# A change to a kernel

A Trainium2 kernel in raw Bass. Each change is traced through the code before it is run; then its result is given, and at the end why.

## The inputs

From the reference program:

~~~python
kernel_name = 'mk_perceiver_d1_seqx_r8_eab2a7'
~~~

The reference program's inputs, by name, type and shape:

~~~text
x: float32 [1, 128, 512]
ctx_4096: float32 [1, 2048, 512]
L0_attn_w_qkv: float32 [6144, 512]
L0_attn_w_dense: float32 [512, 4096]
L0_ffn_W_gate: float16 [1792, 512]
L0_ffn_W_up: float16 [1792, 512]
L0_ffn_W_down: float16 [512, 1792]
~~~

## The kernel

This version passes the check below.

~~~python
from contextlib import ExitStack
import concourse.bass as bass
from concourse import mybir
ALU = mybir.AluOpType
ACT = mybir.ActivationFunctionType
AX_X = mybir.AxisListType.X
F32 = mybir.dt.float32
F32R = mybir.dt.float32r
F16 = mybir.dt.float16
BF16 = mybir.dt.bfloat16
U32 = mybir.dt.uint32
P = 128
TB = 4
RAW_SLOTS = 6
EARLY_SLOTS = 3
AHEAD = 4
WT_SLOTS = 12
TP_BANKS = 3
TURN_SLOTS = 3
TURN_LEAD = 5
LOW_SHARE = 3
ATT_SLOTS = 4
LAST_P, LAST_V = 3, 1
LEAD = 3
EPS = 1e-5
MASKED = -1e30
def plan_blocks(n_ctx, n_kv, n_q):
    blocks = [("ctx", i) for i in range(n_ctx)]
    others = [(kind, i) for i in range(n_kv) for kind in "kv"]
    assert len(others) == AHEAD
    for g in range(AHEAD):
        blocks += [others[g], ("q", g)]
    for g in range(AHEAD, n_q):
        blocks += [("dense", g - AHEAD), ("q", g)]
    return blocks + [("dense", g) for g in range(n_q - AHEAD, n_q)]
def perceiver_layer_kernel(nc: bass.Bass, x, ctx_in, w_qkv, w_dense, w_gate, w_up, w_down, out):
    _, S, D = x.shape
    SK = ctx_in.shape[1]
    HD = w_dense.shape[1]
    M = w_gate.shape[0]
    DH = 128
    KVD = (w_qkv.shape[0] - HD) // 2
    KVH = KVD // DH
    G = HD // KVD
    BW = TB * P
    assert S == P and D == BW and G == TB and SK % BW == 0 and M % (4 * 64) == 0
    SCALE = float(DH) ** -0.5
    NCTX, NKV, NQ = SK // BW, KVD // BW, HD // BW
    BLOCKS = plan_blocks(NCTX, NKV, NQ)
    NB = len(BLOCKS)
    EARLY_BLOCKS = RAW_SLOTS + EARLY_SLOTS
    NU = NB * TB
    last_unit = {k: b * TB + TB - 1 for b, k in enumerate(BLOCKS)}
    by_dve = [BLOCKS[u // TB][0] in "kvq" for u in range(NU)]
    nth = [sum(by_dve[:u]) if by_dve[u] else u - sum(by_dve[:u]) for u in range(NU)]
    tp_units = [u for u in range(NU) if not by_dve[u]]
    turned_units = [u for u in range(NU) if by_dve[u]]
    by_pool = [by_dve[u] and not (u < last_unit["dense", 0] and nth[u] % LOW_SHARE == 0) for u in range(NU)]
    nth_lo = [sum(by_pool[:u]) if by_pool[u] else u - sum(by_pool[:u]) for u in range(NU)]
    PC_IN = D // 4 // 64
    PC_DN = M // 4 // 64
    JG, JD = M // 32, D // 32
    NF = -(-PC_DN // 2)
    with ExitStack() as ctx:
        def sb(name, shape, dt=F32):
            return ctx.enter_context(nc.sbuf_tensor(name, shape, dt))
        def sem(name):
            return ctx.enter_context(nc.semaphore(name))
        raw = sb("raw", [P, RAW_SLOTS, TB, BW])
        wt_hi = sb("wt_hi", [P, WT_SLOTS, BW], F32R)
        wt_lo = sb("wt_lo", [P, WT_SLOTS, BW], F32R)
        ffn_wt = sb("ffn_wt", [P, 3, M * 2])
        turned = sb("turned", [P, TURN_SLOTS, BW])
        x_sb = sb("x_sb", [P, D])
        x1_sb = sb("x1_sb", [P, D])
        xn_sb = sb("xn_sb", [P, D])
        xT_hi = sb("xT_hi", [P, TB, P], F32R)
        xT_lo = sb("xT_lo", [P, TB, P], F32R)
        kT = sb("kT", [P, KVH, P])
        v_hi = sb("v_hi", [P, KVH, P], F32R)
        v_lo = sb("v_lo", [P, KVH, P], F32R)
        qk_sb = sb("qk_sb", [P, BW])
        qT = sb("qT", [P, G * P])
        p_sb = sb("p_sb", [P, G, P])
        pT_hi = sb("pT_hi", [P, G * P], F32R)
        pT_lo = sb("pT_lo", [P, G * P], F32R)
        aT_hi = sb("aT_hi", [P, ATT_SLOTS, G, P], F32R)
        aT_lo = sb("aT_lo", [P, ATT_SLOTS, G, P], F32R)
        ident = sb("ident", [P, P])
        ident_b = sb("ident_b", [P, P], BF16)
        mask = sb("mask", [P, G, P], BF16)
        stats = sb("stats", [P, 3, 6])
        mv = sb("mv", [P, 3, 2])
        rstd = sb("rstd", [P, 3])
        var_eps = sb("var_eps", [P, 3])
        minus_half = sb("minus_half", [P, 1])
        x_max = sb("x_max", [P, NCTX])
        x_negmax = sb("x_negmax", [P, 2])
        x_sum = sb("x_sum", [P, NCTX])
        x_tot = sb("x_tot", [P, 2])
        s_max = sb("s_max", [P, NQ, G])
        s_negmax = sb("s_negmax", [P, NQ, G])
        s_sum = sb("s_sum", [P, NQ, G])
        s_inv = sb("s_inv", [P, NQ, G])
        flat = ffn_wt[:].rearrange("p a b -> p (a b)")
        xp_sb = flat[:, 0:SK].rearrange("p (b n) -> p b n", b=NCTX)
        xpT_sb = flat[:, SK:2 * SK].rearrange("p (b n) -> p b n", b=NCTX)
        early = flat[:, 2 * SK:2 * SK + EARLY_SLOTS * TB * BW].rearrange("p (s t n) -> p s t n", s=EARLY_SLOTS, t=TB)
        def raw_slot(b):
            if b < EARLY_BLOCKS:
                return b, (raw[:, b] if b < RAW_SLOTS else early[:, b - RAW_SLOTS]), None
            s = (b - EARLY_BLOCKS) % RAW_SLOTS
            return s, raw[:, s], (b - EARLY_BLOCKS if b < EARLY_BLOCKS + RAW_SLOTS else b - RAW_SLOTS)
        def raw_count(b):
            before = raw_slot(b)[2]
            parts = 4 if by_dve[TB * b] else 0 if b == 0 else 1
            return 16 * parts + (0 if before is None else raw_count(before))
        GROW = M * 2
        area = raw[:].rearrange("p s t n -> p (s t n)")
        down_at = ((NB - 6 - EARLY_BLOCKS) % RAW_SLOTS) * TB * BW
        down_raw = area[:, down_at:down_at + GROW]
        x2_sb, out_sb = area[:, 0:D], area[:, D:2 * D]
        x3T_hi, x3T_lo = (area[:, n * D:n * D + D // 2].bitcast(F16).rearrange("p (c t) -> p c t", c=TB)
                          for n in (2, 3))
        silu_sb = [area[:, (4 + f) * D:(5 + f) * D] for f in range(NF)]
        h_sb = [area[:, (8 + f) * D:(9 + f) * D] for f in range(NF)]
        assert 12 * D <= down_at and 2 * PC_DN + 2 * NF <= 2 * WT_SLOTS and 2 * NF <= WT_SLOTS
        down_w = [wt_hi[:, k] if k < WT_SLOTS else wt_lo[:, 2 * NF + k - WT_SLOTS] for k in range(2 * PC_DN)]
        hT_hi, hT_lo = wt_lo[:, 0:NF], wt_lo[:, NF:2 * NF]
        bank = [ctx.enter_context(nc.psum_tensor(f"bank{i}", [P, BW], F32)) for i in range(8)]
        tp = bank[0:TP_BANKS]
        x_scores = bank[3:3 + NCTX]
        x_out = bank[7]
        scores, xpose, att_out, dense = bank[4:8]
        def proj_bank(n):
            return dense if n % 2 == 0 and n < 2 * NKV + AHEAD else bank[3]
        raw_landed = [sem(f"raw_landed{i}") for i in range(EARLY_BLOCKS)]
        ctx0_landed = [sem(f"ctx0_landed{c}") for c in range(TB)]
        x_landed = sem("x_landed")
        ffn_landed = [sem(f"ffn_landed{i}") for i in range(3)]
        out_stored = sem("out_stored")
        consts_ready = sem("consts_ready")
        unit_transposed = sem("unit_transposed")
        unit_turned = sem("unit_turned")
        hi_ready = sem("hi_ready")
        lo_ready = sem("lo_ready")
        turned_lo_ready = sem("turned_lo_ready")
        unit_used = sem("unit_used")
        var_ready = sem("var_ready")
        rstd_ready = sem("rstd_ready")
        norm_ready = sem("norm_ready")
        xpose_ready = sem("xpose_ready")
        normT_hi_ready = sem("normT_hi_ready")
        normT_lo_ready = sem("normT_lo_ready")
        qkT_ready = sem("qkT_ready")
        x_negmax_ready = sem("x_negmax_ready")
        x_exp_ready = sem("x_exp_ready")
        x_pT_ready = sem("x_pT_ready")
        x_pT_copied = sem("x_pT_copied")
        x_pv_done = sem("x_pv_done")
        qk_copied = sem("qk_copied")
        v_hi_ready = sem("v_hi_ready")
        v_lo_ready = sem("v_lo_ready")
        scored = sem("scored")
        negmax_ready = sem("negmax_ready")
        exp_ready = sem("exp_ready")
        inv_ready = sem("inv_ready")
        probs_ready = sem("probs_ready")
        pT_ready = sem("pT_ready")
        pT_hi_ready = sem("pT_hi_ready")
        pT_lo_ready = sem("pT_lo_ready")
        att_ready = sem("att_ready")
        aT_hi_ready = sem("aT_hi_ready")
        aT_lo_ready = sem("aT_lo_ready")
        dve_done = sem("dve_done")
        ffn_wt_ready = [sem(f"ffn_wt_ready{i}") for i in range(3)]
        gate_ready = sem("gate_ready")
        up_ready = sem("up_ready")
        silu_ready = sem("silu_ready")
        h_ready = sem("h_ready")
        hT_ready = sem("hT_ready")
        hT_hi_ready = sem("hT_hi_ready")
        down_w_ready = sem("down_w_ready")
        hT_lo_ready = sem("hT_lo_ready")
        down_done = sem("down_done")
        result_ready = sem("result_ready")
        def block_src(kind, i):
            if kind == "dense":
                return w_dense[:, i * BW:(i + 1) * BW].rearrange("(t p) n -> p t n", p=P)
            return ctx_in[0][i * BW:(i + 1) * BW].rearrange("(t p) n -> p t n", p=P)
        def wait_lo(eng, u):
            eng.wait_ge(turned_lo_ready if by_pool[u] else lo_ready, nth_lo[u] + 1)
        def quadrant_src(kind, i, q):
            rows = {"q": w_qkv[0:HD], "k": w_qkv[HD:HD + KVD], "v": w_qkv[HD + KVD:]}[kind]
            return rows[i * BW:(i + 1) * BW, q * P:(q + 1) * P].rearrange("(j b) d -> b j d", b=32)
        def wait_block_used(eng, b):
            if by_dve[TB * b]:
                eng.wait_ge(unit_turned, nth[TB * b + TB - 1] + 1)
            else:
                eng.wait_ge(unit_transposed, nth[TB * b + TB - 1] + 1)
        ffn_raw = [ffn_wt[:, 1, :], ffn_wt[:, 2, :], down_raw]
        ffn_dram = [w_gate, w_up, w_down]
        ffn_pc = [PC_IN, PC_IN, PC_DN]
        ffn_j = [JG, JG, JD]
        ffn_step_j = [512 // (32 * pc) for pc in ffn_pc]
        ffn_ops = [j // s for j, s in zip(ffn_j, ffn_step_j)]
        def ffn_view(w, part):
            return ffn_wt[:, w, :].bitcast(F16).rearrange("p (c n h) -> p c n h", c=ffn_pc[w], h=2)[part]
        PROJ = [k for k in BLOCKS if k[0] in "kvq"]
        QK = [k for k in PROJ if k[0] != "v"]
        COPY, XPOSE, SCORE, INVERSE, PROBS, VALUES = range(6)
        when = {}
        for k in PROJ:
            when[k, COPY], when[k, XPOSE] = last_unit[k] + 1, last_unit[k] + 2
            if k[0] == "q":
                before = ("q", k[1] - 1)
                if k[1] > 0:
                    when[k, XPOSE] = max(when[k, XPOSE], when[before, SCORE] + 1)
                    when[k, COPY] = max(when[k, COPY], when[before, XPOSE] + 1)
                when[k, SCORE] = when[k, XPOSE] + 3
                if k[1] > 0:
                    when[k, SCORE] = max(when[k, SCORE], when[before, PROBS])
                when[k, INVERSE] = when[k, SCORE] + 3
                due_by = last_unit["dense", k[1]] - TB + 1
                when[k, PROBS] = min(when[k, SCORE] + 7, due_by - LAST_P)
                when[k, VALUES] = min(when[k, PROBS] + 3, due_by - LAST_V)
        X_AHEAD = NCTX * TB + TURN_SLOTS
        PV_AHEAD = NCTX * TB + WT_SLOTS
        STEPS = range(NCTX * TB, NU)
        N_LN = 2
        def due(step, stage):
            return [k for k in PROJ if when.get((k, stage)) == step]
        ffn_at = {TB * (NB - 9) + n: (0, n) for n in range(ffn_ops[0])}
        ffn_at |= {TB * (NB - 6) + n: (1, n) for n in range(ffn_ops[1])}
        ffn_at |= {TB * NB - ffn_ops[2] + n: (2, n) for n in range(ffn_ops[2])}
        FFN_AT = EARLY_BLOCKS + RAW_SLOTS
        groups = [min(2, PC_DN - 2 * f) for f in range(NF)]
        gate_bank = [bank[i] for i in (0, 2, 4, 0)]
        up_bank = [bank[i] for i in (1, 3, 6, 1)]
        hT_bank = [bank[i] for i in (5, 2, 5, 2)]
        block = ctx.enter_context(nc.Block())
        @block.sync
        def _(sp):
            sp.dma_start(x_sb[:], x[0]).then_inc(x_landed, 16)
            def load_ffn(w, i):
                pc = ffn_pc[w]
                dst = ffn_raw[w].bitcast(F16).rearrange("p (j d) -> p j d", j=ffn_j[w])
                src = ffn_dram[w][:, i * pc * 64:(i + 1) * pc * 64].rearrange("(j b) d -> b j d", b=32)
                sp.dma_start(dst[32 * i:32 * i + 32], src).then_inc(ffn_landed[w], 16)
            for b, (kind, i) in enumerate(BLOCKS):
                slot, dst, old = raw_slot(b)
                if old is not None and BLOCKS[old][0] == "ctx":
                    sp.wait_ge(x_pv_done, old + 1)
                elif old is not None:
                    wait_block_used(sp, old)
                if 0 <= b - FFN_AT < 8:
                    load_ffn(*divmod(b - FFN_AT, 4))
                if b == NB - 1:
                    for past in (NB - 6, NB - 5):
                        wait_block_used(sp, past)
                    for q in range(4):
                        load_ffn(2, q)
                if by_dve[TB * b]:
                    for q in (0, 2, 1, 3):
                        part = dst[32 * q:32 * q + 32].rearrange("p t n -> p (t n)").rearrange("p (j d) -> p j d", d=P)
                        sp.dma_start(part, quadrant_src(kind, i, q)).then_inc(raw_landed[slot], 16)
                    continue
                src = block_src(kind, i)
                if b == 0:
                    for c in range(TB):
                        s = slice(c * P, (c + 1) * P)
                        sp.dma_start(dst[:, :, s], src[:, :, s]).then_inc(ctx0_landed[c], 16)
                else:
                    sp.dma_start(dst, src).then_inc(raw_landed[slot], 16)
            sp.wait_ge(result_ready, 1)
            sp.dma_start(out[0], out_sb).then_inc(out_stored, 16)
            sp.wait_ge(out_stored, 16)
        CONSTS = 7
        @block.gpsimd
        def _(pool):
            def inverse_root(k):
                pool.wait_ge(var_ready, k + 1)
                nc.gpsimd.tensor_tensor(rstd[:, k:k + 1], var_eps[:, k:k + 1], minus_half[:],
                                        ALU.pow).then_inc(rstd_ready, 1)
            nc.gpsimd.memset(minus_half[:], -0.5).then_inc(consts_ready, 1)
            nc.gpsimd.memset(ident[:], 0.0).then_inc(consts_ready, 1)
            nc.gpsimd.memset(ident_b[:], 0.0).then_inc(consts_ready, 1)
            nc.gpsimd.memset(mask[:], 0.0).then_inc(consts_ready, 1)
            pool.wait_ge(consts_ready, 4)
            for m in (ident, ident_b):
                nc.gpsimd.affine_select(out=m[:], in_=m[:], compare_op=ALU.not_equal, fill=1.0, base=0,
                                        pattern=[[-1, P]], channel_multiplier=1).then_inc(consts_ready, 1)
            nc.gpsimd.affine_select(out=mask[:], in_=mask[:], compare_op=ALU.is_ge, fill=MASKED, base=0,
                                    pattern=[[0, G], [-1, P]], channel_multiplier=1).then_inc(consts_ready, 1)
            done = [0]
            def lows_to(n):
                for u in range(done[0], min(n, NU)):
                    if by_pool[u]:
                        pool.wait_ge(hi_ready, u + 1)
                        nc.gpsimd.tensor_tensor(wt_lo[:, u % WT_SLOTS, :], turned[:, nth[u] % TURN_SLOTS, :],
                                                wt_hi[:, u % WT_SLOTS, :].bitcast(F32),
                                                ALU.subtract).then_inc(turned_lo_ready, 1)
                done[0] = max(done[0], min(n, NU))
            inverse_root(0)
            lows_to(PV_AHEAD)
            inverse_root(1)
            for step in STEPS:
                lows_to(step + LEAD + 1)
                for kind, g in due(step, INVERSE):
                    if kind != "q":
                        continue
                    pool.wait_ge(inv_ready, g + 1)
                    nc.gpsimd.tensor_tensor(p_sb[:], p_sb[:], s_inv[:, g, :].unsqueeze(2).to_broadcast([P, G, P]),
                                            ALU.mult).then_inc(probs_ready, 1)
            inverse_root(2)
        @block.tensor
        def _(pe):
            done = [0]
            def transposes_to(n):
                for u in range(done[0], min(n, NU)):
                    if by_dve[u]:
                        continue
                    b, c = divmod(u, TB)
                    slot, src, _ = raw_slot(b)
                    tp_bank = tp[nth[u] % TP_BANKS]
                    if b == 0:
                        pe.wait_ge(ctx0_landed[c], 16)
                    elif c == 0:
                        pe.wait_ge(raw_landed[slot], raw_count(b))
                    if nth[u] >= TP_BANKS:
                        wait_lo(pe, tp_units[nth[u] - TP_BANKS])
                    for t in range(TB):
                        last = nc.tensor.transpose(tp_bank[:, t * P:(t + 1) * P],
                                                   src[:, t, c * P:(c + 1) * P], ident[:])
                    last.then_inc(unit_transposed, 1)
                done[0] = max(done[0], min(n, NU))
            def transpose4(dst, tile_of, signal):
                for t in range(TB):
                    last = nc.tensor.transpose(dst[:, t * P:(t + 1) * P], tile_of(t), ident[:])
                last.then_inc(signal, 1)
            def left(n):
                kind, i = PROJ[n]
                if kind == "v":
                    pe.wait_ge(v_lo_ready, i + 1)
                else:
                    pe.wait_ge(qk_copied, QK.index(PROJ[n]) + 1)
            def product(u):
                b, c = divmod(u, TB)
                kind, i = BLOCKS[b]
                first, final = c == 0, c == TB - 1
                if kind == "dense":
                    hi, lo, dst = aT_hi[:, i % ATT_SLOTS, c, :], aT_lo[:, i % ATT_SLOTS, c, :], dense
                    first, final = first and i == 0, final and i == NQ - 1
                    if c == 0:
                        pe.wait_ge(aT_lo_ready, i + 1)
                    if first:
                        left(2 * NKV + AHEAD - 2)
                elif kind == "ctx":
                    hi, lo, dst = xT_hi[:, c, :], xT_lo[:, c, :], x_scores[i]
                    if u == 0:
                        pe.wait_ge(normT_lo_ready, 1)
                else:
                    n = PROJ.index((kind, i))
                    hi, lo, dst = xT_hi[:, c, :], xT_lo[:, c, :], proj_bank(n)
                    if c == 0 and n == 0:
                        pe.wait_ge(normT_lo_ready, 2)
                    elif c == 0 and n >= 2:
                        left(n - 1 if proj_bank(n) is proj_bank(n - 1) else n - 2)
                wait_lo(pe, u)
                w_hi, w_lo = wt_hi[:, u % WT_SLOTS, :], wt_lo[:, u % WT_SLOTS, :]
                nc.tensor.matmul(dst[:], hi, w_hi, start=first, stop=False)
                nc.tensor.matmul(dst[:], hi, w_lo, start=False, stop=False)
                nc.tensor.matmul(dst[:], lo, w_hi, start=False, stop=final).then_inc(unit_used, 1)
            pe.wait_ge(consts_ready, CONSTS)
            transposes_to(1)
            pe.wait_ge(norm_ready, 1)
            transpose4(bank[7], lambda t: xn_sb[:, t * P:(t + 1) * P], xpose_ready)
            for u in range(NCTX * TB):
                transposes_to(u + LEAD + 1)
                product(u)
            for b in range(NCTX):
                pe.wait_ge(x_exp_ready, b + 1)
                transpose4(x_scores[b], lambda t: xp_sb[:, b, t * P:(t + 1) * P], x_pT_ready)
            for b in range(NCTX):
                pe.wait_ge(x_pT_copied, b + 1)
                for t in range(TB):
                    mm = nc.tensor.matmul(x_out[:], xpT_sb[:, b, t * P:(t + 1) * P], raw[:, b, t, :],
                                          start=(b == 0 and t == 0), stop=(b == NCTX - 1 and t == TB - 1))
                mm.then_inc(x_pv_done, 1)
            pe.wait_ge(norm_ready, 2)
            transpose4(xpose, lambda t: xn_sb[:, t * P:(t + 1) * P], xpose_ready)
            transposed = {"qk": 0, "probs": 0}
            def xpose_left():
                if transposed["qk"] > 0:
                    pe.wait_ge(qkT_ready, transposed["qk"])
                if transposed["probs"] > 0:
                    pe.wait_ge(pT_lo_ready, transposed["probs"])
            def transpose_qk(j):
                pe.wait_ge(qk_copied, j + 1)
                xpose_left()
                transposed["qk"] += 1
                transpose4(xpose, lambda t: qk_sb[:, t * P:(t + 1) * P], xpose_ready)
            def score(g):
                pe.wait_ge(qkT_ready, QK.index(("q", g)) + 1)
                if g >= 1:
                    pe.wait_ge(exp_ready, G * g)
                nc.tensor.matmul(scores[:], ident_b[:], mask[:].rearrange("p g t -> p (g t)"),
                                 start=True, stop=False)
                for h in range(G):
                    s = slice(h * P, (h + 1) * P)
                    mm = nc.tensor.matmul(scores[:, s], qT[:, s], kT[:, g, :], start=False, stop=(h == G - 1))
                mm.then_inc(scored, 1)
            def transpose_probs(g):
                pe.wait_ge(probs_ready, g + 1)
                xpose_left()
                transposed["probs"] += 1
                transpose4(xpose, lambda t: p_sb[:, t, :], pT_ready)
            def values(g):
                pe.wait_ge(pT_lo_ready, g + 1)
                if g % TB == 0:
                    pe.wait_ge(v_lo_ready, g // TB + 1)
                if g >= 1:
                    pe.wait_ge(aT_lo_ready, g)
                nc.tensor.matmul(att_out[:], v_hi[:, g, :], pT_hi[:], start=True, stop=False)
                nc.tensor.matmul(att_out[:], v_hi[:, g, :], pT_lo[:], start=False, stop=False)
                nc.tensor.matmul(att_out[:], v_lo[:, g, :], pT_hi[:], start=False, stop=True).then_inc(att_ready, 1)
            for step in STEPS:
                transposes_to(step + LEAD + 1)
                for kind, i in due(step, XPOSE):
                    if kind != "v":
                        transpose_qk(QK.index((kind, i)))
                for kind, i in due(step, SCORE):
                    if kind == "q":
                        score(i)
                for kind, i in due(step, PROBS):
                    if kind == "q":
                        transpose_probs(i)
                for kind, i in due(step, VALUES):
                    if kind == "q":
                        values(i)
                product(step)
            pe.wait_ge(norm_ready, 3)
            xpose_left()
            transpose4(xpose, lambda t: xn_sb[:, t * P:(t + 1) * P], xpose_ready)
            def gate_up(f):
                n = 64 * groups[f]
                if f == 0:
                    pe.wait_ge(normT_lo_ready, 3)
                    for w in range(2):
                        pe.wait_ge(ffn_wt_ready[w], ffn_ops[w])
                if f == NF - 1:
                    pe.wait_ge(h_ready, 1)
                for w, dst, signal in ((0, gate_bank[f], gate_ready), (1, up_bank[f], up_ready)):
                    view = ffn_wt[:, w, :].bitcast(F16).rearrange("p (c i m h) -> p c i m h", c=PC_IN, i=4, h=2)
                    for c in range(TB):
                        mv_w = view[:, c // 2, :, 128 * f:128 * f + n, c % 2]
                        o = dst[:, 0:4 * n].rearrange("p (i m) -> p i m", i=4)
                        nc.tensor.matmul(o, x3T_hi[:, c, :], mv_w, start=(c == 0), stop=False)
                        mm = nc.tensor.matmul(o, x3T_lo[:, c, :], mv_w, start=False, stop=(c == TB - 1))
                    mm.then_inc(signal, 1)
            def transpose_h(f):
                pe.wait_ge(h_ready, f + 1)
                if f >= 2:
                    pe.wait_ge(hT_lo_ready, f - 1)
                for t in range(2 * groups[f]):
                    last = nc.tensor.transpose(hT_bank[f][:, t * P:(t + 1) * P], h_sb[f][:, t * P:(t + 1) * P], ident[:])
                last.then_inc(hT_ready, 1)
            def down(f):
                pe.wait_ge(hT_lo_ready, f + 1)
                for t in range(2 * groups[f]):
                    k = 4 * f + t
                    pe.wait_ge(down_w_ready, k + 1)
                    nc.tensor.matmul(x_out[:], hT_hi[:, f, t * P:(t + 1) * P], down_w[k], start=(k == 0), stop=False)
                    mm = nc.tensor.matmul(x_out[:], hT_lo[:, f, t * P:(t + 1) * P], down_w[k], start=False,
                                          stop=(k == 2 * PC_DN - 1))
                if f == NF - 1:
                    mm.then_inc(down_done, 1)
            for f in range(NF + 2):
                if f < NF:
                    gate_up(f)
                if 1 <= f <= NF:
                    transpose_h(f - 1)
                if f >= 2:
                    down(f - 2)
        @block.scalar
        def _(act):
            done = [0]
            def highs_to(n):
                for u in range(done[0], min(n, NU)):
                    if by_dve[u]:
                        act.wait_ge(unit_turned, nth[u] + 1)
                        src = turned[:, nth[u] % TURN_SLOTS, :]
                    else:
                        act.wait_ge(unit_transposed, nth[u] + 1)
                        src = tp[nth[u] % TP_BANKS][:]
                    if u >= WT_SLOTS:
                        act.wait_ge(unit_used, u - WT_SLOTS + 1)
                    nc.scalar.activation(wt_hi[:, u % WT_SLOTS, :], src, ACT.Copy).then_inc(hi_ready, 1)
                done[0] = max(done[0], min(n, NU))
            highs_to(1)
            act.wait_ge(xpose_ready, 1)
            nc.scalar.activation(xT_hi[:].rearrange("p c t -> p (c t)"), bank[7][:], ACT.Copy).then_inc(normT_hi_ready, 1)
            for u in range(NCTX * TB):
                highs_to(u + LEAD + 1)
            highs_to(X_AHEAD)
            act.wait_ge(x_negmax_ready, 1)
            for b in range(NCTX):
                nc.scalar.activation(xp_sb[:, b, :], x_scores[b][:], ACT.Exp, bias=x_negmax[:, 0:1],
                                     accum_out=x_sum[:, b:b + 1]).then_inc(x_exp_ready, 1)
            highs_to(PV_AHEAD)
            act.wait_ge(xpose_ready, 2)
            nc.scalar.activation(xT_hi[:].rearrange("p c t -> p (c t)"), xpose[:], ACT.Copy).then_inc(normT_hi_ready, 1)
            for step in STEPS:
                highs_to(step + LEAD + 1)
                for kind, i in due(step, COPY):
                    act.wait_ge(unit_used, last_unit[kind, i] + 1)
                    src = proj_bank(PROJ.index((kind, i)))
                    if kind == "v":
                        nc.scalar.activation(v_hi[:, TB * i:TB * i + TB, :].rearrange("p h e -> p (h e)"), src[:],
                                             ACT.Copy).then_inc(v_hi_ready, 1)
                    else:
                        j = QK.index((kind, i))
                        act.wait_ge(xpose_ready, N_LN + j)
                        nc.scalar.activation(qk_sb[:], src[:], ACT.Copy).then_inc(qk_copied, 1)
                for kind, i in due(step, XPOSE):
                    if kind == "v":
                        continue
                    act.wait_ge(xpose_ready, N_LN + QK.index((kind, i)) + 1)
                    if kind == "k":
                        dst = kT[:, TB * i:TB * i + TB, :].rearrange("p h t -> p (h t)")
                    else:
                        dst = qT[:]
                        if i >= 1:
                            act.wait_ge(scored, i)
                    nc.scalar.activation(dst, xpose[:], ACT.Copy).then_inc(qkT_ready, 1)
                for kind, i in due(step, SCORE):
                    if kind != "q":
                        continue
                    act.wait_ge(negmax_ready, i + 1)
                    if i >= 1:
                        act.wait_ge(pT_ready, i)
                    for h in range(G):
                        nc.scalar.activation(p_sb[:, h, :], scores[:, h * P:(h + 1) * P], ACT.Exp,
                                             bias=s_negmax[:, i, h:h + 1], scale=SCALE,
                                             accum_out=s_sum[:, i, h:h + 1]).then_inc(exp_ready, 1)
                for kind, i in due(step, PROBS):
                    if kind != "q":
                        continue
                    act.wait_ge(pT_ready, i + 1)
                    if i >= 1:
                        act.wait_ge(att_ready, i)
                    nc.scalar.activation(pT_hi[:], xpose[:], ACT.Copy).then_inc(pT_hi_ready, 1)
                for kind, i in due(step, VALUES):
                    if kind != "q":
                        continue
                    act.wait_ge(att_ready, i + 1)
                    if i >= ATT_SLOTS:
                        act.wait_ge(unit_used, last_unit["dense", i - ATT_SLOTS] + 1)
                    nc.scalar.activation(aT_hi[:, i % ATT_SLOTS].rearrange("p h t -> p (h t)"), att_out[:],
                                         ACT.Copy).then_inc(aT_hi_ready, 1)
            act.wait_ge(xpose_ready, N_LN + len(QK) + 1)
            act.wait_ge(unit_transposed, nth[NU - 1] + 1)
            nc.scalar.activation(x3T_hi.rearrange("p c t -> p (c t)"), xpose[:], ACT.Copy).then_inc(normT_hi_ready, 1)
            act.wait_ge(ffn_wt_ready[2], ffn_ops[2])
            view = ffn_wt[:, 2, :].bitcast(F16).rearrange("p (c n h) -> p c h n", c=PC_DN, h=2)
            def down_weights(k0, k1):
                for k in range(k0, min(k1, 2 * PC_DN)):
                    nc.scalar.activation(down_w[k], view[:, k // 2, k % 2, :], ACT.Copy).then_inc(down_w_ready, 1)
            down_weights(0, 7)
            for f in range(NF + 1):
                if f < NF:
                    n = 256 * groups[f]
                    act.wait_ge(gate_ready, f + 1)
                    nc.scalar.activation(silu_sb[f][:, 0:n], gate_bank[f][:, 0:n], ACT.Silu).then_inc(silu_ready, 1)
                if f >= 1:
                    n = 256 * groups[f - 1]
                    act.wait_ge(hT_ready, f)
                    nc.scalar.activation(hT_hi[:, f - 1, 0:n], hT_bank[f - 1][:, 0:n], ACT.Copy).then_inc(hT_hi_ready, 1)
                down_weights(7 + 3 * f, 10 + 3 * f)
        @block.vector
        def _(dve):
            chain = [0]
            def link(ins):
                chain[0] += 1
                ins.then_inc(dve_done, 1)
                dve.wait_ge(dve_done, chain[0])
            done = [0]
            turns_done = [0]
            def turns_to(n):
                for u in range(turns_done[0], min(n, NU)):
                    if not by_dve[u]:
                        continue
                    b, c = divmod(u, TB)
                    slot, src, _ = raw_slot(b)
                    if c == 0:
                        dve.wait_ge(raw_landed[slot], raw_count(b))
                    if nth[u] >= TURN_SLOTS:
                        wait_lo(dve, turned_units[nth[u] - TURN_SLOTS])
                    part = src.rearrange("p t n -> p (t n)").rearrange("p (j d) -> p j d", d=P)[:, :, 32 * c:32 * c + 32]
                    nc.vector.transpose(turned[:, nth[u] % TURN_SLOTS, :].rearrange("p (j b) -> p j b", b=32),
                                        part).then_inc(unit_turned, 1)
                turns_done[0] = max(turns_done[0], min(n, NU))
            def lows_to(n):
                for u in range(done[0], min(n, NU)):
                    if by_pool[u]:
                        continue
                    dve.wait_ge(hi_ready, u + 1)
                    src = turned[:, nth[u] % TURN_SLOTS, :] if by_dve[u] else tp[nth[u] % TP_BANKS][:]
                    nc.vector.tensor_tensor(wt_lo[:, u % WT_SLOTS, :], src,
                                            wt_hi[:, u % WT_SLOTS, :].bitcast(F32), ALU.subtract).then_inc(lo_ready, 1)
                done[0] = max(done[0], min(n, NU))
            def paired(v, c):
                return v.rearrange("p (i c a h) -> p c h i a", i=4, c=c, h=2)
            def chunked(v, c):
                return v.rearrange("p (c h i a) -> p c h i a", c=c, h=2, i=4)
            def norm(k, src):
                link(nc.vector.bn_stats(stats[:, k, :], src))
                link(nc.vector.bn_aggr(mv[:, k, :], stats[:, k, :]))
                nc.vector.tensor_scalar(var_eps[:, k:k + 1], mv[:, k, 1:2], EPS, None, ALU.add).then_inc(var_ready, 1)
                dve.wait_ge(rstd_ready, k + 1)
                parts = [(xn_sb[:], src)]
                if k == 1:
                    parts = [(xn_sb[:].rearrange("p (c i a) -> p c i a", c=TB, i=4),
                              src.rearrange("p (i c a) -> p c i a", i=4, c=TB))]
                if k == 2:
                    parts = [(chunked(xn_sb[:], PC_IN)[:, c], paired(src, PC_IN)[:, c]) for c in range(PC_IN)]
                for dst, part in parts:
                    last = nc.vector.tensor_scalar(dst, part, mv[:, k, 0:1], rstd[:, k:k + 1], ALU.subtract, ALU.mult)
                last.then_inc(norm_ready, 1)
            def ffn_transpose(w, n):
                if n == 0:
                    dve.wait_ge(ffn_landed[w], 64)
                    if w >= 1:
                        dve.wait_ge(ffn_wt_ready[w - 1], ffn_ops[w - 1])
                j0, j1 = n * ffn_step_j[w], (n + 1) * ffn_step_j[w]
                pc = ffn_pc[w]
                src = ffn_raw[w].bitcast(U32)[:, j0 * pc * 32:j1 * pc * 32]
                dst = ffn_wt[:, w, :].bitcast(U32).rearrange("p (c j b) -> p j c b", c=pc, b=32)[:, j0:j1]
                nc.vector.transpose(dst, src.rearrange("p (j c a) -> p j c a", c=pc, a=32)).then_inc(ffn_wt_ready[w], 1)
            dve.wait_ge(x_landed, 16)
            norm(0, x_sb[:])
            lows_to(1)
            dve.wait_ge(normT_hi_ready, 1)
            nc.vector.tensor_tensor(xT_lo[:].rearrange("p c t -> p (c t)"), bank[7][:],
                                    xT_hi[:].rearrange("p c t -> p (c t)").bitcast(F32),
                                    ALU.subtract).then_inc(normT_lo_ready, 1)
            for u in range(NCTX * TB):
                lows_to(u + LEAD + 1)
                if u == NCTX * TB - TB:
                    turns_to(X_AHEAD)
                if u % TB == TB - 1:
                    b = u // TB
                    dve.wait_ge(unit_used, u + 1)
                    nc.vector.tensor_reduce(x_max[:, b:b + 1], x_scores[b][:], AX_X, ALU.max).then_inc(dve_done, 1)
                    chain[0] += 1
            dve.wait_ge(dve_done, chain[0])
            link(nc.vector.tensor_reduce(x_negmax[:, 1:2], x_max[:], AX_X, ALU.max))
            nc.vector.tensor_scalar(x_negmax[:, 0:1], x_negmax[:, 1:2], -1.0, None, ALU.mult).then_inc(x_negmax_ready, 1)
            for b in range(NCTX):
                dve.wait_ge(x_pT_ready, b + 1)
                nc.vector.tensor_copy(xpT_sb[:, b, :], x_scores[b][:]).then_inc(x_pT_copied, 1)
            link(nc.vector.tensor_reduce(x_tot[:, 0:1], x_sum[:], AX_X, ALU.add))
            link(nc.vector.reciprocal(x_tot[:, 1:2], x_tot[:, 0:1]))
            for u in range(X_AHEAD, PV_AHEAD):
                turns_to(u + 1)
                lows_to(u - TURN_SLOTS + 2)
            lows_to(PV_AHEAD)
            dve.wait_ge(x_pv_done, NCTX)
            link(nc.vector.scalar_tensor_tensor(out=x1_sb[:], in0=x_out[:], scalar=x_tot[:, 1:2], in1=x_sb[:],
                                                op0=ALU.mult, op1=ALU.add))
            norm(1, x1_sb[:])
            dve.wait_ge(normT_hi_ready, 2)
            nc.vector.tensor_tensor(xT_lo[:].rearrange("p c t -> p (c t)"), xpose[:],
                                    xT_hi[:].rearrange("p c t -> p (c t)").bitcast(F32),
                                    ALU.subtract).then_inc(normT_lo_ready, 1)
            for step in STEPS:
                turns_to(step + TURN_LEAD + 1)
                lows_to(step + LEAD + 1)
                for kind, i in due(step, COPY):
                    if kind == "v":
                        dve.wait_ge(v_hi_ready, i + 1)
                        s = slice(TB * i, TB * i + TB)
                        nc.vector.tensor_tensor(v_lo[:, s, :].rearrange("p h e -> p (h e)"),
                                                proj_bank(PROJ.index((kind, i)))[:],
                                                v_hi[:, s, :].rearrange("p h e -> p (h e)").bitcast(F32),
                                                ALU.subtract).then_inc(v_lo_ready, 1)
                for kind, i in due(step, SCORE):
                    if kind != "q":
                        continue
                    dve.wait_ge(scored, i + 1)
                    link(nc.vector.tensor_reduce(s_max[:, i, :], scores[:].rearrange("p (g t) -> p g t", g=G),
                                                 AX_X, ALU.max))
                    nc.vector.tensor_scalar(s_negmax[:, i, :], s_max[:, i, :], -SCALE, None,
                                            ALU.mult).then_inc(negmax_ready, 1)
                if step in ffn_at:
                    ffn_transpose(*ffn_at[step])
                for kind, i in due(step, INVERSE):
                    if kind != "q":
                        continue
                    dve.wait_ge(exp_ready, G * (i + 1))
                    nc.vector.reciprocal(s_inv[:, i, :], s_sum[:, i, :]).then_inc(inv_ready, 1)
                for kind, i in due(step, PROBS):
                    if kind != "q":
                        continue
                    dve.wait_ge(pT_hi_ready, i + 1)
                    nc.vector.tensor_tensor(pT_lo[:], xpose[:], pT_hi[:].bitcast(F32), ALU.subtract)\
                        .then_inc(pT_lo_ready, 1)
                for kind, i in due(step, VALUES):
                    if kind != "q":
                        continue
                    dve.wait_ge(aT_hi_ready, i + 1)
                    nc.vector.tensor_tensor(aT_lo[:, i % ATT_SLOTS].rearrange("p h t -> p (h t)"), att_out[:],
                                            aT_hi[:, i % ATT_SLOTS].rearrange("p h t -> p (h t)").bitcast(F32),
                                            ALU.subtract).then_inc(aT_lo_ready, 1)
            dve.wait_ge(unit_used, NU)
            link(nc.vector.tensor_tensor(x2_sb, dense[:], x1_sb[:], ALU.add))
            norm(2, x2_sb)
            dve.wait_ge(normT_hi_ready, 3)
            nc.vector.tensor_tensor(x3T_lo.rearrange("p c t -> p (c t)"), xpose[:],
                                    x3T_hi.rearrange("p c t -> p (c t)"), ALU.subtract).then_inc(normT_lo_ready, 1)
            for f in range(NF + 1):
                if f < NF:
                    n = 256 * groups[f]
                    dve.wait_ge(silu_ready, f + 1)
                    dve.wait_ge(up_ready, f + 1)
                    c = groups[f]
                    for k in range(c):
                        last = nc.vector.tensor_tensor(chunked(h_sb[f][:, 0:n], c)[:, k],
                                                       paired(up_bank[f][:, 0:n], c)[:, k],
                                                       paired(silu_sb[f][:, 0:n], c)[:, k], ALU.mult)
                    last.then_inc(h_ready, 1)
                if f >= 1:
                    n = 256 * groups[f - 1]
                    dve.wait_ge(hT_hi_ready, f)
                    nc.vector.tensor_tensor(hT_lo[:, f - 1, 0:n], hT_bank[f - 1][:, 0:n],
                                            hT_hi[:, f - 1, 0:n].bitcast(F32), ALU.subtract).then_inc(hT_lo_ready, 1)
            dve.wait_ge(down_done, 1)
            nc.vector.tensor_tensor(out_sb, x_out[:], x2_sb, ALU.add).then_inc(result_ready, 1)
_INS = ["x", "ctx_4096", "L0_attn_w_qkv", "L0_attn_w_dense", "L0_ffn_W_gate", "L0_ffn_W_up", "L0_ffn_W_down"]
def kernel(**inputs):
    import numpy as np
    import concourse.bacc as bacc
    from concourse.bass_utils import run_bass_kernel_spmd
    nc = bacc.Bacc("TRN2", target_bir_lowering=False, num_devices=1)
    arrays, args = {}, []
    for name in _INS:
        a = np.ascontiguousarray(inputs[name])
        arrays[f"in_{name}"] = a
        args.append(nc.dram_tensor(f"in_{name}", a.shape, mybir.dt.from_np(a.dtype), kind="ExternalInput").ap())
    out = nc.dram_tensor("out", inputs["x"].shape, F32, kind="ExternalOutput").ap()
    perceiver_layer_kernel(nc, *args, out)
    r = run_bass_kernel_spmd(nc, [arrays], core_ids=[0])
    return r.results[0]["out"]
~~~

## The check

Each version is built for the chip and then run in the instruction-level simulator with its race detector on. The run must end, and the outputs must be finite and agree with the reference within bounds. A version can fail by a data race, a semaphore race, a deadlock, NaN or inf, wrong values, a read of memory that it has not written, or a refusal by the build. The simulator fills memory that was never written with NaN and refuses most reads of bytes that still belong to an earlier tile.

## Change 1, to the kernel above

~~~diff
--- before.py
+++ after.py
@@ -17,7 +17,7 @@
 WT_SLOTS = 12
 TP_BANKS = 3
 TURN_SLOTS = 3
-TURN_LEAD = 5
+TURN_LEAD, HIGH_LEAD, LOW_LEAD = 8, 7, 6
 LOW_SHARE = 3
 ATT_SLOTS = 4
 LAST_P, LAST_V = 3, 1
@@ -55,8 +55,8 @@
     nth = [sum(by_dve[:u]) if by_dve[u] else u - sum(by_dve[:u]) for u in range(NU)]
     tp_units = [u for u in range(NU) if not by_dve[u]]
     turned_units = [u for u in range(NU) if by_dve[u]]
-    by_pool = [by_dve[u] and not (u < last_unit["dense", 0] and nth[u] % LOW_SHARE == 0) for u in range(NU)]
-    nth_lo = [sum(by_pool[:u]) if by_pool[u] else u - sum(by_pool[:u]) for u in range(NU)]
+    shared = [by_dve[u] and u < last_unit["dense", 0] and nth[u] % LOW_SHARE == 0 for u in range(NU)]
+    nth_low = [sum(shared[:u]) if shared[u] else nth[u] - by_dve[u] * sum(shared[:u]) for u in range(NU)]
     PC_IN = D // 4 // 64
     PC_DN = M // 4 // 64
     JG, JD = M // 32, D // 32
@@ -143,6 +143,8 @@
         unit_transposed = sem("unit_transposed")
         unit_turned = sem("unit_turned")
         hi_ready = sem("hi_ready")
+        turned_hi_ready = sem("turned_hi_ready")
+        shared_lo_ready = sem("shared_lo_ready")
         lo_ready = sem("lo_ready")
         turned_lo_ready = sem("turned_lo_ready")
         unit_used = sem("unit_used")
@@ -189,7 +191,8 @@
                 return w_dense[:, i * BW:(i + 1) * BW].rearrange("(t p) n -> p t n", p=P)
             return ctx_in[0][i * BW:(i + 1) * BW].rearrange("(t p) n -> p t n", p=P)
         def wait_lo(eng, u):
-            eng.wait_ge(turned_lo_ready if by_pool[u] else lo_ready, nth_lo[u] + 1)
+            signal = shared_lo_ready if shared[u] else turned_lo_ready if by_dve[u] else lo_ready
+            eng.wait_ge(signal, nth_low[u] + 1)
         def quadrant_src(kind, i, q):
             rows = {"q": w_qkv[0:HD], "k": w_qkv[HD:HD + KVD], "v": w_qkv[HD + KVD:]}[kind]
             return rows[i * BW:(i + 1) * BW, q * P:(q + 1) * P].rearrange("(j b) d -> b j d", b=32)
@@ -295,8 +298,8 @@
             done = [0]
             def lows_to(n):
                 for u in range(done[0], min(n, NU)):
-                    if by_pool[u]:
-                        pool.wait_ge(hi_ready, u + 1)
+                    if by_dve[u] and not shared[u]:
+                        pool.wait_ge(turned_hi_ready, nth[u] + 1)
                         nc.gpsimd.tensor_tensor(wt_lo[:, u % WT_SLOTS, :], turned[:, nth[u] % TURN_SLOTS, :],
                                                 wt_hi[:, u % WT_SLOTS, :].bitcast(F32),
                                                 ALU.subtract).then_inc(turned_lo_ready, 1)
@@ -305,7 +308,7 @@
             lows_to(PV_AHEAD)
             inverse_root(1)
             for step in STEPS:
-                lows_to(step + LEAD + 1)
+                lows_to(step + LOW_LEAD + 1)
                 for kind, g in due(step, INVERSE):
                     if kind != "q":
                         continue
@@ -485,33 +488,39 @@
         @block.scalar
         def _(act):
             done = [0]
+            def high(u, src, signal):
+                if u >= WT_SLOTS:
+                    act.wait_ge(unit_used, u - WT_SLOTS + 1)
+                nc.scalar.activation(wt_hi[:, u % WT_SLOTS, :], src, ACT.Copy).then_inc(signal, 1)
             def highs_to(n):
                 for u in range(done[0], min(n, NU)):
+                    if not by_dve[u]:
+                        act.wait_ge(unit_transposed, nth[u] + 1)
+                        high(u, tp[nth[u] % TP_BANKS][:], hi_ready)
+                done[0] = max(done[0], min(n, NU))
+            turns_done = [0]
+            def turned_highs_to(n):
+                for u in range(turns_done[0], min(n, NU)):
                     if by_dve[u]:
                         act.wait_ge(unit_turned, nth[u] + 1)
-                        src = turned[:, nth[u] % TURN_SLOTS, :]
-                    else:
-                        act.wait_ge(unit_transposed, nth[u] + 1)
-                        src = tp[nth[u] % TP_BANKS][:]
-                    if u >= WT_SLOTS:
-                        act.wait_ge(unit_used, u - WT_SLOTS + 1)
-                    nc.scalar.activation(wt_hi[:, u % WT_SLOTS, :], src, ACT.Copy).then_inc(hi_ready, 1)
-                done[0] = max(done[0], min(n, NU))
+                        high(u, turned[:, nth[u] % TURN_SLOTS, :], turned_hi_ready)
+                turns_done[0] = max(turns_done[0], min(n, NU))
             highs_to(1)
             act.wait_ge(xpose_ready, 1)
             nc.scalar.activation(xT_hi[:].rearrange("p c t -> p (c t)"), bank[7][:], ACT.Copy).then_inc(normT_hi_ready, 1)
             for u in range(NCTX * TB):
                 highs_to(u + LEAD + 1)
-            highs_to(X_AHEAD)
+            turned_highs_to(X_AHEAD)
             act.wait_ge(x_negmax_ready, 1)
             for b in range(NCTX):
                 nc.scalar.activation(xp_sb[:, b, :], x_scores[b][:], ACT.Exp, bias=x_negmax[:, 0:1],
                                      accum_out=x_sum[:, b:b + 1]).then_inc(x_exp_ready, 1)
-            highs_to(PV_AHEAD)
+            turned_highs_to(PV_AHEAD)
             act.wait_ge(xpose_ready, 2)
             nc.scalar.activation(xT_hi[:].rearrange("p c t -> p (c t)"), xpose[:], ACT.Copy).then_inc(normT_hi_ready, 1)
             for step in STEPS:
                 highs_to(step + LEAD + 1)
+                turned_highs_to(step + HIGH_LEAD + 1)
                 for kind, i in due(step, COPY):
                     act.wait_ge(unit_used, last_unit[kind, i] + 1)
                     src = proj_bank(PROJ.index((kind, i)))
@@ -600,15 +609,22 @@
                     nc.vector.transpose(turned[:, nth[u] % TURN_SLOTS, :].rearrange("p (j b) -> p j b", b=32),
                                         part).then_inc(unit_turned, 1)
                 turns_done[0] = max(turns_done[0], min(n, NU))
+            def low(u, src):
+                nc.vector.tensor_tensor(wt_lo[:, u % WT_SLOTS, :], src, wt_hi[:, u % WT_SLOTS, :].bitcast(F32),
+                                        ALU.subtract).then_inc(shared_lo_ready if by_dve[u] else lo_ready, 1)
             def lows_to(n):
                 for u in range(done[0], min(n, NU)):
-                    if by_pool[u]:
-                        continue
-                    dve.wait_ge(hi_ready, u + 1)
-                    src = turned[:, nth[u] % TURN_SLOTS, :] if by_dve[u] else tp[nth[u] % TP_BANKS][:]
-                    nc.vector.tensor_tensor(wt_lo[:, u % WT_SLOTS, :], src,
-                                            wt_hi[:, u % WT_SLOTS, :].bitcast(F32), ALU.subtract).then_inc(lo_ready, 1)
+                    if not by_dve[u]:
+                        dve.wait_ge(hi_ready, nth[u] + 1)
+                        low(u, tp[nth[u] % TP_BANKS][:])
                 done[0] = max(done[0], min(n, NU))
+            shared_done = [0]
+            def shared_lows_to(n):
+                for u in range(shared_done[0], min(n, NU)):
+                    if shared[u]:
+                        dve.wait_ge(turned_hi_ready, nth[u] + 1)
+                        low(u, turned[:, nth[u] % TURN_SLOTS, :])
+                shared_done[0] = max(shared_done[0], min(n, NU))
             def paired(v, c):
                 return v.rearrange("p (i c a h) -> p c h i a", i=4, c=c, h=2)
             def chunked(v, c):
@@ -662,9 +678,9 @@
             link(nc.vector.tensor_reduce(x_tot[:, 0:1], x_sum[:], AX_X, ALU.add))
             link(nc.vector.reciprocal(x_tot[:, 1:2], x_tot[:, 0:1]))
             for u in range(X_AHEAD, PV_AHEAD):
+                shared_lows_to(u - TURN_SLOTS + 1)
                 turns_to(u + 1)
-                lows_to(u - TURN_SLOTS + 2)
-            lows_to(PV_AHEAD)
+            shared_lows_to(PV_AHEAD)
             dve.wait_ge(x_pv_done, NCTX)
             link(nc.vector.scalar_tensor_tensor(out=x1_sb[:], in0=x_out[:], scalar=x_tot[:, 1:2], in1=x_sb[:],
                                                 op0=ALU.mult, op1=ALU.add))
@@ -676,6 +692,7 @@
             for step in STEPS:
                 turns_to(step + TURN_LEAD + 1)
                 lows_to(step + LEAD + 1)
+                shared_lows_to(step + LOW_LEAD + 1)
                 for kind, i in due(step, COPY):
                     if kind == "v":
                         dve.wait_ge(v_hi_ready, i + 1)
~~~

### Trace

1. Hunks, in order:
   - Constants: `TURN_LEAD` 5 becomes 8; `HIGH_LEAD` 7 and `LOW_LEAD` 6 are new.
   - `by_pool`/`nth_lo` become `shared`/`nth_low`.
   - Two semaphores: `turned_hi_ready`, `shared_lo_ready`.
   - `wait_lo` picks one of three signals.
   - Pool `lows_to`: waits on `turned_hi_ready`, main-loop lead 6.
   - ACT: `highs_to` splits into PE-transposed units and `turned_highs_to`; the prelude calls `highs_to(X_AHEAD)` and `highs_to(PV_AHEAD)` become the latter.
   - DVE: `lows_to` keeps only PE-transposed units; `shared_lows_to` is added; the prelude order changes; one main-loop call is added.
   - Memory touched: `turned` (3 slots), `wt_hi`/`wt_lo` (12 slots), `tp` banks 0-2. Nothing is allocated besides semaphores.

2. Sizes. `len(others) == AHEAD` gives NKV=2, so KVD=1024, HD=4096, NQ=8. NB = NCTX+20. `x_scores = bank[3:3 + NCTX]` must stay off bank 7, and `12 * D <= down_at` needs (NCTX+5)%6 ≥ 3, so NCTX=4, NB=24, NU=96.
   - Context units are 0-15.
   - Turned units are 16-47 (nth 0-31), 52-55 (32-35), 60-63, 68-71 and 76-79 (44-47).
   - PE units are 0-15, 48-51 (nth 16-19), 56-59, 64-67, 72-75 and 80-95.
   - `shared` holds for u<51 and nth%3==0: units 16, 19, ..., 46.

3. Do the counts in `wait_lo` match increments? u=16: shared, count 0, waits 1. u=17: nth 1 minus 1 = 0, first Pool low. u=18: 1. u=19: shared, 1. u=20: 4-2=2, third Pool low. u=52: 32-11=21, and Pool has lowered 32-11=21 earlier units. For PE unit 48, `by_dve[u] * sum` is 0, so it is nth 16, and `lo_ready` has 16 increments before it. Each signal has one incrementing engine, in rising unit order: ACT for both hi signals, Pool for `turned_lo_ready`, DVE for `lo_ready` and `shared_lo_ready`. No wait can be met by a stranger's increment. No use of `by_pool` or `nth_lo` remains, and all new names are defined before use.

4. Does reuse of `wt_hi`/`wt_lo` slots stay ordered? `high` waits `unit_used` ≥ u-11 before writing slot u%12, so product u-12 is complete. The low waits on the matching `hi_ready` or `turned_hi_ready`, so its `wt_lo` write follows the same product. `product` waits the low, which follows the high. Writing unit s+7 at ACT step s needs product s-5, already in PE order. High 28 needs `unit_used` 17, met by product 16. Issuing it ahead of lower-numbered PE units only touches other slots. Closed.

5. Does `turned` stay safe with the longer lead? The turn of nth waits `wait_lo(dve, turned_units[nth[u] - TURN_SLOTS])`. That low read the slot and waited the ACT high, so both readers have finished. The lead cannot outrun three slots, as the wait enforces it. For shared units the wait is on DVE's own semaphore, which is an explicit completion wait.

6. Could DVE wait for a low that it issues later? Main loop: turn s+8 needs low s+5 in a contiguous run. At step s-1, `shared_lows_to(step + LOW_LEAD + 1)` covers up to s-1+6 = s+5. It fits exactly. First trips: the prelude turns through 27 and lowers through 27, so steps 16-19 turn nothing. Step 20 turns 28, needing 25 (prelude). Step 23 turns 31, needing shared 28, covered at step 22. Step 44 turns 52, whose predecessor is nth 29, unit 45, lowered by Pool at its step 39. Unit 55 needs 52, Pool step 46, while DVE is at step 47. Last: step 71 turns 79, needing 76, Pool step 70.

7. Prelude. `turns_to(X_AHEAD)` turns 16-18, and ACT's `turned_highs_to(19)` follows its context highs and precedes the exponentials, so it needs no later DVE work. DVE u=19: `shared_lows_to(17)` lowers 16, then turn 19. u=20: turn 20 needs 17, a Pool low, whose high is out. u=22: `shared_lows_to(20)` lowers 19, then turn 22. u=27: `shared_lows_to(25)` has lowered through 22, turn 27 needs Pool's 24. The final call lowers 25. High 19 lies behind ACT's exponentials, which wait `x_negmax_ready`, produced before this loop. Pool completes `lows_to(28)` before `inverse_root(1)`, while DVE asks for that rstd only afterwards. No cycle.

8. Main-loop cycle search, step s:
   - Pool low s+6 waits high s+6, at ACT step s-1.
   - ACT high s+7 waits turn s+7, at the start of DVE step s-1.
   - DVE turn s+8 waits Pool low s+5, at the start of Pool step s-1.
   - DVE shared low s+6 waits ACT step s-1.
   - The PE-unit chain at lead 3 runs transpose, high, low at the heads of step s.

   ACT ends step s-1 needing PE step s-1 and DVE step s-1 items such as `negmax_ready`; those do not need ACT beyond an earlier or equal place. The Pool INVERSE item at step r sits behind lows needing only ACT step r-1, against ACT step r before. For q0, SCORE is 28, INVERSE 31, PROBS 35; for q7, 84, 87, 89. Every edge goes to an earlier step or an earlier place in the same step. Closed.

9. Does an earlier turn ask for a DMA that depends on later work? Block 9 (unit 36) is turned at DVE step 28 and needs `x_pv_done` 1. Block 13 (unit 52) at step 44 needs block 4 turned, and the preceding SP entry needs `x_pv_done` 4. Block 17 (step 60) needs block 11 turned, through unit 47. Block 19 (step 68) needs block 13 turned, behind block 18, which waits for unit 51's transposition at PE step 48. FFN loads into the area of early blocks 6-8 begin at block 15, after `unit_turned` for block 9, which is later in DVE order. Closed.

10. PSUM banks 0-2: transposition of PE unit nth waits the low of nth-3, which waited `hi_ready`, nth-2. So ACT and DVE read one bank in turn, and PE rewrites it after both. The PSUM page of the Trainium skill requires any two engines to be kept apart by bank and quadrant; this chain does so. Pool's lows touch only SBUF operands (`turned`, `wt_hi`, `wt_lo`).

11. Tail. `down_w` and `hT_hi` reuse `wt_hi`/`wt_lo` after `xpose_ready` for the third norm, which follows product 95 and hence every low. Unchanged `unit_transposed` and `unit_used` totals still reach 48 and 96.

12. Weighing: counts, slots, banks and the step order all close. The riskiest new access is DVE's turn of s+8 over a `turned` slot whose shared low is its own; `shared_lows_to(step + LOW_LEAD + 1)` one step earlier closes it with no slack to spare. The forecast is that the version passes.

Verdict before the run: it passes the check (chance of passing: 90 in 100).

### Result

The version passed the check.

## Why change 1 passed

A near version deadlocked:

~~~text
DeadlockException: Deadlock detected!
simulate(): machine quiescent with 27 timeline(s) still parked — deadlock:
  core 0 I-1383: parked on SemWait { wait: SyncWait { sync_type: semaphore, id: 120, ant_name: Some("unit_turned"), wait_mode: sem_ge_imm, wait_value: Some(4), wait_reg: None }, receive_overhead_ns: 4 }
  core 0 I-171: parked on SemWait { wait: SyncWait { sync_type: semaphore, id: 122, ant_name: Some("turned_hi_ready"), wait_mode: sem_ge_imm, wait_value: Some(5), wait_reg: None }, receive_overhead_ns: 35 }
[cut]
~~~

From that version to this one:

~~~diff
--- before.py
+++ after.py
@@ -679,6 +679,6 @@
             link(nc.vector.reciprocal(x_tot[:, 1:2], x_tot[:, 0:1]))
             for u in range(X_AHEAD, PV_AHEAD):
+                shared_lows_to(u - TURN_SLOTS + 1)
                 turns_to(u + 1)
-                shared_lows_to(u - TURN_SLOTS + 2)
             shared_lows_to(PV_AHEAD)
             dve.wait_ge(x_pv_done, NCTX)
~~~

The easiest break was in the prelude, and the near version broke there. `turns_to(X_AHEAD)` fills the three `turned` slots with units 16 to 18. At u=19 the turn has nth 3, so `wait_lo(dve, turned_units[nth[u] - TURN_SLOTS])` waits for the low of unit 16. Unit 16 is shared, so that low is issued by DVE itself.

The near version called `turns_to(u + 1)` first and the shared low after it, so DVE waited for its own later instruction. The message fits: ACT's high of unit 19 needs `unit_turned` 4, and Pool's low of unit 20 needs `turned_hi_ready` 5. DVE's own parked wait, `shared_lo_ready` 1, is likely; it is not in the printed part.

In this version `shared_lows_to(u - TURN_SLOTS + 1)` comes first: at u=19 it is `shared_lows_to(17)`, which lowers unit 16. At u=22 and u=25 it lowers 19 and 22 before their slots are turned again.

The kernel before the change had turn before low too, but its context loop ran `lows_to(u + LEAD + 1)` up to 19, and its call at u=13, `lows_to(17)`, had already lowered unit 16. The changed `lows_to` skips turned units, so that protection went.

The rule comes from the code: an in-order queue cannot wait for an increment from its own later instruction.

The trace in hindsight. The forecast was right. Step 7 decided it: it ran u=19 by hand with `shared_lows_to(17)` before the turn and continued through u=27, the very order that the near version lacked. Step 6 did the same for the main loop; its numbers recount, with step 23 turning unit 31 (nth 15) after unit 28 was lowered at step 22. Step 12 named the main-loop turn as riskiest, while the near run shows the prelude failing; step 7 had closed that. The pass settles the doubts about cycles and DMA order in steps 8 and 9 in the simulator; the chip is not run.

To carry over. When one engine's work is split into separate issue lists, check each slot-reuse wait against increments that the same engine issues, starting with the first reuse in the prelude, and see which earlier call used to cover it.
